# A change to a kernel

A Trainium2 kernel in raw Bass. Each change is traced through the code before it is run; then its result is given, and at the end why.

## The inputs

The reference program's inputs, by name, type and shape:

~~~text
L0_attn_x: float32 [1, 4096, 512]
L0_attn_w_qkv: float32 [1536, 512]
L0_attn_w_swiglu: float32 [4096, 512]
L0_attn_w_out: float32 [512, 2048]
L0_ffn_gate_up_packed: int32 [2816, 64]
L0_ffn_gate_up_scales: float16 [4, 2816]
L0_ffn_down_packed: int32 [512, 176]
L0_ffn_down_scales: float16 [11, 512]
L0_c: float32 [1, 512]
L0_wmod: float32 [512, 3072]
~~~

## The kernel

This version passes the check below. Parts that the changes do not touch are left out, as marked.

~~~python
from contextlib import ExitStack
import concourse.bass as bass
from concourse import mybir
ALU = mybir.AluOpType
ACT = mybir.ActivationFunctionType
F32 = mybir.dt.float32
F16 = mybir.dt.float16
# ... lines 8 to 14 stand in the diff
    DT = D // P
    FT = woutT.shape[0] // P
    I_T = gu_scales.shape[1] // 2
    GU = DT * 2 * I_T * P
    QKV = 3 * DT
    DOWN = I_T * D
    LN_EPS, RMS_EPS, CUM_EPS, FFN_EPS = 1e-5, 1.1920929e-07, 1e-6, 1e-6
    xT_t = xT.rearrange("(c p) s -> p c s", p=P)
    outT_t = outT.rearrange("(c p) s -> p c s", p=P)
    h_dram = nc.dram_tensor("h_scratch", [D, S], F32, kind="Internal").ap()
    x1_dram = nc.dram_tensor("x1_scratch", [D, S], F32, kind="Internal").ap()
    h_t = h_dram.rearrange("(c p) s -> p c s", p=P)
    x1_t = x1_dram.rearrange("(c p) s -> p c s", p=P)
    gu_dram = nc.dram_tensor("gu_scratch", [P, GU], BF16, kind="Internal").ap()
    down_hi_dram = nc.dram_tensor("down_hi_scratch", [P, DOWN], F16, kind="Internal").ap()
    down_lo_dram = nc.dram_tensor("down_lo_scratch", [P, DOWN], BF16, kind="Internal").ap()
    whole = ExitStack()
    with whole:
        def sem(name):
            return whole.enter_context(nc.semaphore(name))
        def keep(name, shape, dt):
            return whole.enter_context(nc.sbuf_tensor(name, shape, dt))
        mod = keep("mod", [P, 24], F32)
        ones = keep("ones", [P, P], F32)
        eps = keep("eps", [P, 3], F32)
        wqkv = keep("wqkv", [P, 2, DT, QKV * P], F16)
        values = wqkv[:].rearrange("p a c n -> p (a c n)")[:, 0:GU].bitcast(BF16)
        H = keep("H", [P, 2, DT, T], F16)
        gu_16 = keep("gu_16", [P, 2 * I_T, DT], F16)
        gu_s = keep("gu_s", [P, 2 * I_T, DT], F32)
        bank = [whole.enter_context(nc.psum_tensor(f"bank{i}", [P, T], F32)) for i in range(8)]
        SA, CA, GA, SB, CB, GB = (slice(DT * i, DT * i + DT) for i in range(6))
        mixer(nc, locals())
        ffn(nc, locals())
# ... lines 49 to 53 left out
def mixer(nc, v):
    P_, T, NB, DT, FT, QKV, S = P, v["T"], v["NB"], v["DT"], v["FT"], v["QKV"], v["S"]
    mod, ones, eps, bank = v["mod"], v["ones"], v["eps"], v["bank"]
    SA, CA, GA = v["SA"], v["CA"], v["GA"]
    GB = v["GB"]
    xT_t, h_t, x1_t = v["xT_t"], v["h_t"], v["x1_t"]
    GU, DOWN = v["GU"], v["DOWN"]
    SB, CB = v["SB"], v["CB"]
    gu_16, gu_s = v["gu_16"], v["gu_s"]
    CUM_EPS = v["CUM_EPS"]
    GU_CHUNKS, DOWN_CHUNKS = 4, 2
    CHUNKS = GU_CHUNKS + DOWN_CHUNKS
    CH = GU // (NB * GU_CHUNKS)
    assert CH * NB * GU_CHUNKS == GU and CH * NB * DOWN_CHUNKS == DOWN
    with ExitStack() as ctx:
        def sb(name, shape, dt):
            return ctx.enter_context(nc.sbuf_tensor(name, shape, dt))
        def sem(name):
            return v["sem"]("a_" + name)
        wqkv = v["wqkv"]
        wsw = sb("wsw", [P, 2, DT, 2 * FT * P], F16)
        wout = sb("wout", [P, 2, FT, DT * P], F16)
        X = sb("X", [P, DT, T], F32)
        H = v["H"]
        K = sb("K", [P, DT, T], F32)
        V = sb("V", [P, DT, T], F32)
        Q = sb("Q", [P, DT, T], F32)
        Y = sb("Y", [P, 2, DT, T], F16)
        SQ = sb("SQ", [P, 2, T], F32)
        RS = sb("RS", [P, T], F32)
        RD = sb("RD", [P, 2, T], F32)
        late = sb("late", [P, 4 * T], F32)
        UG = late[:, 0:2 * T].bitcast(F16).rearrange("p (b h t) -> p b h t", b=2, h=2)
        G = late[:, 2 * T:3 * T]
        XR = late[:, 3 * T:4 * T]
# ... lines 89 to 95 stand in the diff
        SLOT = [0, 1, 0, 1, 0]
        WAVE = {VAR: 0, HSQ: 1, KSQ: 2, QSQ: 3}
        word = sb("word", [P, 2, CH], I32)
        row = sb("row", [P, 2, CH], F16)
        low3 = sb("low3", [P, CH], I32)
# ... lines 101 to 104 left out
        val_hi = sb("val_hi", [P, CH], F16)
        lane = sb("lane", [P, 1], I32)
        shift = sb("shift", [P, 1], I32)
        const_ready = sem("const_ready")
        c_loaded = sem("c_loaded")
# ... lines 110 to 123 stand in the diff
        sq_sum = sem("sq_sum")
        reduced = sem("reduced")
        centred = sem("centred")
        root = sem("root")
        recip = sem("recip")
# ... lines 129 to 135 left out
        qkv_out = sem("qkv_out")
# ... lines 137 to 142 left out
        k_carry = sem("k_carry")
        v_carry = sem("v_carry")
# ... lines 145 to 157 left out
        Y_high = sem("Y_high")
        Y_low = sem("Y_low")
# ... lines 160 to 171 left out
        wide_stored = sem("wide_stored")
        values_loaded = sem("values_loaded")
        gu_scales_loaded, gu_scales_ready = sem("gu_scales_loaded"), sem("gu_scales_ready")
        def tok(b):
            return bass.ds(b * T, T)
# ... lines 177 to 183 stand in the diff
        STAGES = [K[:], V[:], Q[:], Y[:].rearrange("p a c t -> p (a c t)").bitcast(F32).rearrange("p (c t) -> p c t", t=T),
# ... lines 185 to 197 stand in the diff
        def _(sp):
            def load_x(b):
                if not (isinstance(b, int) and b == 0):
                    sp.wait_ge(H_low, DT * b)
                sp.dma_start(X[:], xT_t[:, :, tok(b)]).then_inc(x_loaded, 16)
# ... lines 203 to 205 left out
            def residual(b):
                stored, free, ready = counts(sp, 16 * (b + 1), 16 * DT * b, DT * b + 1)
                sp.wait_ge(h_stored, stored)
                for c in range(DT):
# ... lines 210 to 213 left out
                    sp.dma_start(HR[:], h_t[:, c, tok(b)]).then_inc(res_loaded, 16)
                    sp.wait_ge(x1_ready, ready)
                    sp.dma_start(x1_t[:, c, tok(b)], XR).then_inc(x1_stored, 16)
            def wide_load(b):
# ... lines 218 to 221 left out
                sp.dma_start(K[:], xT_t[:, :, tok(b)]).then_inc(wide_loaded, 16)
                sp.wait_ge(h_stored, 16 * (b + 1))
                sp.dma_start(Q[:], h_t[:, :, tok(b)]).then_inc(wide_loaded, 16)
            def wide_store(b):
                sp.wait_ge(x1_ready, DT * (b + 1))
                sp.dma_start(x1_t[:, :, tok(b)], K[:]).then_inc(wide_stored, 16)
            def load_words(b, k):
                at = (GU_CHUNKS * b + k) * CH if k < GU_CHUNKS else GU + (DOWN_CHUNKS * b + k - GU_CHUNKS) * CH
# ... lines 230 to 235 left out
                sp.dma_start(word[:, k % 2, :], v["packed"][:, bass.ds(at, CH)]).then_inc(words_loaded[k % 2], 16)
                if k >= GU_CHUNKS:
                    if not (isinstance(b, int) and b == 0):
                        sp.wait_ge(decoded, CHUNKS * b)
                    sp.dma_start(row[:, k - GU_CHUNKS, :],
                                 v["down_scales"][:, bass.ds((DOWN_CHUNKS * b + k - GU_CHUNKS) * CH, CH)].to_broadcast([P, CH])
                                 ).then_inc(rows_loaded, 16)
            def store_values(b, k):
                at = (GU_CHUNKS * b + k) * CH if k < GU_CHUNKS else (DOWN_CHUNKS * b + k - GU_CHUNKS) * CH
                counts(sp, at * 2)
                sp.wait_ge(decoded, CHUNKS * b + k + 1)
                at = bass.ds(at, CH)
                if k < GU_CHUNKS:
                    sp.dma_start(v["gu_dram"][:, at], val[:]).then_inc(part_stored, 16)
                else:
                    sp.dma_start(v["down_hi_dram"][:, at], val_hi[:]).then_inc(part_stored, 16)
# ... lines 252 to 279 stand in the diff
                load_words(b, 1)
                if s1:
                    load_x(b + 2)
                elif b == NB - 1:
# ... lines 284 to 293 left out
                for k in range(2, CHUNKS):
# ... lines 295 to 297 left out
                    if not s1 and b == NB - 1 and k == GU_CHUNKS - 1:
                        sp.wait_ge(qkv_done, QKV * NB)
# ... lines 300 to 318 left out
        def _(pe):
            def reduce(kind, b):
                slot = SLOT[kind]
                if kind == MEAN:
                    pe.wait_ge(tile_sum, 3 * (b + 1))
                else:
                    pe.wait_ge(sq_sum, 3 * (4 * b + WAVE[kind] + 1))
                if kind in (HSQ,):
                    pe.wait_ge(centred, DT * (b + 1))
                elif kind == QSQ:
                    pe.wait_ge(root, 4 * b + 2)
                elif kind == KSQ:
                    pe.wait_ge(root, 4 * b + 1)
                elif not (isinstance(b, int) and b == 0):
                    pe.wait_ge(root, 4 * b)
                nc.tensor.matmul(R_BANK[slot][:], ones[:], RS[:], start=True, stop=True).then_inc(reduced, 1)
            def three_pass(out, w, x, kt, last_kt, first=0):
                for k in range(kt):
                    for pw, px in ((0, 0), (1, 0), (0, 1)):
                        mm = nc.tensor.matmul(out, w(pw, k), x(px, k), start=(k == 0 and pw == 0 and px == 0),
                                              stop=(k == kt - 1 and px == 1))
                return mm
            def qkv(b):
# ... lines 342 to 348 stand in the diff
                        if n >= 2:
                            pe.wait_ge(qkv_out, QKV * b + n - 1)
                        elif not (isinstance(b, int) and b == 0):
                            if not (isinstance(b, int) and b == 1):
                                pe.wait_ge((ug_ready, g_silu)[n], FT * (b - 1))
                            pe.wait_ge(qkv_out, QKV * b)
# ... lines 355 to 363 stand in the diff
                if j == 0 and not (isinstance(b, int) and b == 0):
                    pe.wait_ge(res_sum, DT * b)
                for c in range(DT):
                    for pw, px in ((0, 0), (1, 0), (0, 1)):
                        mm = nc.tensor.matmul(O_BANK[c][:], wout[:, pw, j, c * P:(c + 1) * P], UG[:, j % 2, px, :],
# ... lines 369 to 374 stand in the diff
                    for which, out, done, read in ((1, G_BANK, g_done, g_silu), (0, U_BANK, u_done, ug_ready)):
                        if j == 0:
                            if not (isinstance(b, int) and b == 0):
                                pe.wait_ge(read, FT * b)
                            pe.wait_ge(qkv_out, QKV * (b + 2 if s2 else b + 1))
                        else:
                            pe.wait_ge(read, FT * b + j)
                        col = (which * FT + j) * P
                        three_pass(out[:], lambda pw, k: wsw[:, pw, k, col:col + P],
                                   lambda px, k: Y[:, px, k, :], DT, 0).then_inc(done, 1)
                    if s1 and j in (1, 5, 10):
                        reduce({1: MEAN, 5: VAR, 10: HSQ}[j], b + 2)
                    if not s1 and not s2 and j in (3, 7):
                        reduce({3: MEAN, 7: VAR}[j], NB)
                    if j:
                        output(b, j - 1)
                output(b, FT - 1)
            def iteration(b, s2, s1):
                if s2:
# ... lines 394 to 420 stand in the diff
            iteration(NB - 2, True, False)
            iteration(NB - 1, False, False)
        @block.scalar
        def _(act):
            def square(kind, b, src, ready, per, c0=0):
                use = 4 * b + WAVE[kind]
                for c in range(DT):
                    act.wait_ge(ready, per * b + c0 + c + 1)
                    if c >= 2:
                        act.wait_ge(sq_sum, 3 * use + 1)
                    elif not (isinstance(b, int) and b == 0 and kind == VAR):
                        act.wait_ge(sq_sum, 3 * use - 1 + c)
                    nc.scalar.activation(SQ[:, c % 2, :], src[:, c, :], ACT.Square).then_inc(squared, 1)
            def sqrt(kind, b):
                slot = SLOT[kind]
                use = 4 * b + WAVE[kind]
                act.wait_ge(reduced, 5 * b + kind + 1)
                if kind == VAR:
                    if not (isinstance(b, int) and b == 0):
                        act.wait_ge(k_norm, DT * b)
                elif kind == HSQ:
                    if not (isinstance(b, int) and b == 0):
                        act.wait_ge(q_norm, DT * b)
                elif kind == KSQ:
                    act.wait_ge(scaled, DT * (b + 1))
                else:
                    act.wait_ge(hn_ready, DT * (b + 1))
                nc.scalar.activation(RD[:, slot, :], R_BANK[slot][:], ACT.Sqrt,
                                     bias=eps[:, (0 if kind == VAR else 1):(1 if kind == VAR else 2)]).then_inc(root, 1)
            def s1_var(b):
                square(VAR, b, X, centred, DT)
            def s1_h(b):
                square(HSQ, b, X, h_ready, DT)
            def s1_split(b, ready=hn_ready):
                for c in range(DT):
                    act.wait_ge(ready, DT * b + c + 1)
                    if c == 0 and not (isinstance(b, int) and b == 0):
                        act.wait_ge(qkv_done, QKV * b)
                    nc.scalar.activation(H[:, 0, c, :], X[:, c, :], ACT.Copy).then_inc(H_high, 1)
            def copy_out(b, n, dst):
# ... lines 461 to 473 stand in the diff
                for c in range(DT):
                    copy_out(b, DT + c, Q)
                copy_out(b, 2 * DT, V)
                square(QSQ, b, Q, qkv_out, QKV, c0=DT)
                for c in range(1, DT):
                    copy_out(b, 2 * DT + c, V)
            def s2_exp(b):
                for c in range(DT):
                    act.wait_ge(k_norm, DT * b + c + 1)
                    nc.scalar.activation(K[:, c, :], K[:, c, :], ACT.Exp).then_inc(k_exp, 1)
            def s2_exp_q(b):
                for c in range(DT):
                    act.wait_ge(q_norm, DT * b + c + 1)
                    nc.scalar.activation(Q[:, c, :], Q[:, c, :], ACT.Exp, scale=-1.0).then_inc(q_exp, 1)
            def s2_split(b):
# ... lines 489 to 495 stand in the diff
            def silu(b, j):
                act.wait_ge(g_done, FT * b + j + 1)
                if not (isinstance(b, int) and b == 0 and j == 0):
                    act.wait_ge(UG_low, FT * b + j)
                nc.scalar.activation(G, G_BANK[:], ACT.Silu).then_inc(g_silu, 1)
            def high(b, j):
                act.wait_ge(ug_ready, FT * b + j + 1)
                if j >= 2:
                    act.wait_ge(out_used, FT * b + j - 1)
                elif not (isinstance(b, int) and b == 0):
                    act.wait_ge(out_used, FT * b)
                nc.scalar.activation(UG[:, j % 2, 0, :], G, ACT.Copy).then_inc(UG_high, 1)
            def iteration(b, s2, s1):
                if s2:
                    s2_copies(b + 1)
                    sqrt(KSQ, b + 1)
                    sqrt(QSQ, b + 1)
                for j in range(FT):
# ... lines 514 to 520 left out
                    if s1 and j == 6:
                        sqrt(VAR, b + 2)
                    if s1 and j == 9:
                        s1_h(b + 2)
                    if s1 and j == 11:
                        sqrt(HSQ, b + 2)
                    if not s1 and not s2:
                        if j == 5:
                            s1_var(NB)
                        if j == 8:
                            sqrt(VAR, NB)
                    high(b, j)
                    if s1 and j == 14:
                        s1_split(b + 2)
                    if not s1 and not s2 and j == 11:
                        s1_split(NB, h_ready)
# ... lines 537 to 566 stand in the diff
            with act.Fori(1, NB - 2) as b:
                iteration(b, True, True)
            iteration(NB - 2, True, False)
            iteration(NB - 1, False, False)
        @block.gpsimd
        def _(pool):
            def add_squares(kind, b):
# ... lines 574 to 576 left out
                nc.gpsimd.tensor_tensor(RS[:], SQ[:, 0, :], SQ[:, 1, :], ALU.add).then_inc(sq_sum, 1)
                for c in range(2, DT):
                    pool.wait_ge(squared, DT * use + c + 1)
                    pool.wait_ge(sq_sum, 3 * use + c - 1)
                    nc.gpsimd.tensor_tensor(RS[:], RS[:], SQ[:, c % 2, :], ALU.add).then_inc(sq_sum, 1)
            def add_x(b):
# ... lines 583 to 585 left out
                nc.gpsimd.tensor_tensor(RS[:], X[:, 0, :], X[:, 1, :], ALU.add).then_inc(tile_sum, 1)
                for c in range(2, DT):
                    pool.wait_ge(tile_sum, 3 * b + c - 1)
                    nc.gpsimd.tensor_tensor(RS[:], RS[:], X[:, c, :], ALU.add).then_inc(tile_sum, 1)
            def weigh(b):
                for c in range(DT):
                    pool.wait_ge(k_exp, DT * b + c + 1)
                    pool.wait_ge(qkv_out, QKV * (b + 1))
                    nc.gpsimd.tensor_tensor(V[:, c, :], K[:, c, :], V[:, c, :], ALU.mult).then_inc(wv_ready, 1)
            def low(b, j):
                pool.wait_ge(UG_high, FT * b + j + 1)
                nc.gpsimd.tensor_tensor(UG[:, j % 2, 1, :], G, UG[:, j % 2, 0, :], ALU.subtract).then_inc(UG_low, 1)
            def iteration(b, s2, s1):
                if s2:
                    add_squares(KSQ, b + 1)
                    add_squares(QSQ, b + 1)
                for j in range(FT):
                    if s1 and j == 4:
                        add_squares(VAR, b + 2)
                    if s1 and j == 9:
                        add_squares(HSQ, b + 2)
                    if not s1 and not s2 and j == 5:
                        add_squares(VAR, NB)
                    low(b, j)
                    if not s1 and not s2 and j == 1:
                        add_x(NB)
                    if s1 and j == 0:
# ... lines 613 to 643 stand in the diff
            iteration(NB - 2, True, False)
            iteration(NB - 1, False, False)
        @block.vector
        def _(dve):
            def inverse(kind, b):
                n = 4 * b + WAVE[kind] + 1
                dve.wait_ge(root, n)
                nc.vector.reciprocal(RD[:, SLOT[kind], :], RD[:, SLOT[kind], :]).then_inc(recip, 1)
                dve.wait_ge(recip, n)
            def times(dst, a, b_, done):
                nc.vector.tensor_tensor(dst, a, b_, ALU.mult).then_inc(done, 1)
            def s1_centre(b):
                dve.wait_ge(reduced, 5 * b + MEAN + 1)
                for c in range(DT):
                    nc.vector.tensor_tensor(X[:, c, :], X[:, c, :], R_BANK[SLOT[MEAN]][:], ALU.subtract).then_inc(centred, 1)
            def s1_modulate(b, CA=CA, SA=SA):
                dve.wait_ge(squared, DT * (4 * b + WAVE[VAR] + 1))
                for c in range(DT):
                    times(X[:, c, :], X[:, c, :], RD[:, SLOT[VAR], :], scaled)
                for c in range(DT):
                    dve.wait_ge(scaled, DT * b + c + 1)
                    nc.vector.tensor_scalar(X[:, c, :], X[:, c, :], mod[:, CA][:, c:c + 1], mod[:, SA][:, c:c + 1],
                                            ALU.mult, ALU.add).then_inc(h_ready, 1)
# ... lines 667 to 671 left out
            def s1_low(b):
                for c in range(DT):
                    dve.wait_ge(H_high, DT * b + c + 1)
                    nc.vector.tensor_tensor(H[:, 1, c, :], X[:, c, :], H[:, 0, c, :], ALU.subtract).then_inc(H_low, 1)
# ... lines 676 to 681 left out
            def scan(b, buf, which, ready, done, copied):
                for c in range(DT):
# ... lines 684 to 688 left out
                    nc.vector.tensor_tensor_scan(buf[:, c, :], run[:], buf[:, c, :],
                                                 0.0 if first else carry[:, which, c:c + 1],
                                                 ALU.mult, ALU.add).then_inc(done, 1)
# ... lines 692 to 695 left out
            def s2_denominator(b):
                for c in range(DT):
                    dve.wait_ge(k_carry, DT * b + c + 1)
                    nc.vector.tensor_scalar(K[:, c, :], K[:, c, :], CUM_EPS, None, ALU.add).then_inc(k_eps, 1)
                for c in range(DT):
                    dve.wait_ge(k_eps, DT * b + c + 1)
                    dve.wait_ge(q_exp, DT * b + c + 1)
                    nc.vector.scalar_tensor_tensor(K[:, c, :], Q[:, c, :], 1.0, K[:, c, :],
                                                   ALU.add, ALU.mult).then_inc(denominator, 1)
            def s2_invert(b, c):
                dve.wait_ge(denominator, DT * b + c + 1)
                nc.vector.reciprocal(K[:, c, :], K[:, c, :]).then_inc(inverted, 1)
            def s2_y(b):
                for c in range(DT):
                    dve.wait_ge(inverted, DT * b + c + 1)
                    dve.wait_ge(v_carry, DT * b + c + 1)
                    times(V[:, c, :], V[:, c, :], K[:, c, :], y_ready)
            def s2_low(b):
                for c in range(DT):
                    dve.wait_ge(Y_high, DT * b + c + 1)
                    nc.vector.tensor_tensor(Y[:, 1, c, :], V[:, c, :], Y[:, 0, c, :], ALU.subtract).then_inc(Y_low, 1)
# ... lines 717 to 738 left out
            def decode_chunk(b, k):
# ... lines 740 to 749 left out
                nc.vector.scalar_tensor_tensor(t1[:], t1[:], -16.0, t2[:], ALU.add, ALU.add).then_inc(decode[2], 1)
                dve.wait_ge(decode[2], n)
                dve.wait_ge(words_used, n)
                nc.vector.tensor_scalar(t2[:], bit3[:], -0.125, 0.5, ALU.mult, ALU.add).then_inc(decode[3], 1)
# ... lines 754 to 757 left out
                if k < GU_CHUNKS:
                    nc.vector.tensor_tensor(val[:], t1[:], t2[:], ALU.mult).then_inc(decoded, 1)
                else:
                    m = DOWN_CHUNKS * b + k - GU_CHUNKS + 1
                    nc.vector.tensor_tensor(t1[:], t1[:], t2[:], ALU.mult).then_inc(decode[4], 1)
                    dve.wait_ge(decode[4], 2 * m - 1)
                    dve.wait_ge(rows_loaded, 16 * m)
                    nc.vector.tensor_tensor(t1[:], t1[:], row[:, k - GU_CHUNKS, :], ALU.mult).then_inc(decode[4], 1)
# ... lines 766 to 768 left out
                    nc.vector.tensor_tensor(val[:], t1[:], val_hi[:], ALU.subtract).then_inc(decoded, 1)
                dve.wait_ge(decoded, n)
            def iteration(b, s2, s1):
                if s2:
                    inverse(KSQ, b + 1)
                for j in range(FT):
# ... lines 775 to 809 left out
                    if not s1 and not s2:
                        if j == 4:
                            s1_centre(NB)
                        if j == 9:
                            inverse(VAR, NB)
                            s1_modulate(NB, CB, SB)
                        if j == 12:
                            s1_low(NB)
                    if j in (0, 6, 10, 11, 12, 14):
                        decode_chunk(b, (0, 6, 10, 11, 12, 14).index(j))
                if s2:
                    s2_low(b + 1)
                if s1:
# ... lines 823 to 835 stand in the diff
            nc.vector.tensor_copy(shift[:], lane[:]).then_inc(shift_ready, 1)
            dve.wait_ge(shift_ready, 2)
            nc.vector.memset(ones[:], 1.0 / (DT * P)).then_inc(mod_step, 1)
            nc.vector.memset(eps[:, 0:1], v["LN_EPS"]).then_inc(mod_step, 1)
            nc.vector.memset(eps[:, 1:2], v["RMS_EPS"]).then_inc(mod_step, 1)
            nc.vector.memset(eps[:, 2:3], v["FFN_EPS"]).then_inc(mod_step, 1)
# ... lines 842 to 899 stand in the diff
            s2_low(0)
            iteration(0, True, True)
            with dve.Fori(1, NB - 2) as b:
                iteration(b, True, True)
            iteration(NB - 2, True, False)
            iteration(NB - 1, False, False)
def ffn(nc, v):
    T, NB, DT, I_T, GU, D = v["T"], v["NB"], v["DT"], v["I_T"], v["GU"], v["D"]
    mod, ones, eps, bank = v["mod"], v["ones"], v["eps"], v["bank"]
    SB, CB, GB = v["SB"], v["CB"], v["GB"]
    x1_t, outT_t = v["x1_t"], v["outT_t"]
    NSUM = DT - 1
    with ExitStack() as ctx:
        def sb(name, shape, dt):
            return ctx.enter_context(nc.sbuf_tensor("f_" + name, shape, dt))
        def sem(name):
            return v["sem"]("f_" + name)
        DOWN = v["DOWN"]
        gu_s, values = v["gu_s"], v["values"]
# ... lines 919 to 921 left out
        H = [v["H"], sb("H1", [P, 2, DT, T], F16)]
# ... lines 923 to 929 left out
        HH = sb("HH", [P, 3, 2, T], F16)
        Y = sb("Y", [P, DT, T], F32)
        X = sb("X", [P, DT, T], F32)
        EV = bank[0:3]
        R = bank[3]
        O = bank[4:8]
# ... lines 936 to 938 left out
        EV_BANK = [m % 3 for m in range(GROUPS)]
# ... lines 940 to 1009 left out
        def _(pe):
# ... lines 1011 to 1023 left out
            def down(b, j, c):
# ... lines 1025 to 1032 left out
                for w, part in ((down_hi, 0), (down_lo, 0), (down_hi, 1)):
                    mm = nc.tensor.matmul(O[c][:], w[:, col:col + P], HH[:, slot(j), part, :],
# ... lines 1035 to 1038 left out
            def iteration(b, s, prev, nxt):
# ... lines 1040 to 1042 left out
                for j in range(I_T):
                    for m in range(GROUPS):
# ... lines 1045 to 1059 left out
                        for part in range(2):
                            mm = nc.tensor.matmul(EV[EV_BANK[m]][:], values[:, col:col + P], H[s][:, part, g, :],
# ... lines 1062 to 1075 left out
        def _(act):
            def square(k, c, ring, src, ready, done, sums):
                act.wait_ge(ready, DT * k + c + 1)
                if c == 0 and not first(k):
                    act.wait_ge(sums, NSUM * k)
                nc.scalar.activation(ring[:, c, :], src[:, c, :], ACT.Square).then_inc(done, 1)
# ... lines 1082 to 1100 left out
            def split(b, s, c):
                if not first(b - 1):
                    act.wait_ge(group_done, GROUPS * I_T * (b - 1))
                act.wait_ge(scaled, DT * (b - 1) + c + 1)
                nc.scalar.activation(H[s][:, 0, c, :], N[:, c, :], ACT.Identity,
                                     bias=mod[:, SB][:, c:c + 1]).then_inc(H_high, 1)
# ... lines 1107 to 1153 left out
        def _(pool):
            def add(k, n, tiles, rs, done, sums, reduced, reductions):
# ... lines 1156 to 1173 left out
            def half(b, j, which):
# ... lines 1175 to 1204 left out
        def _(dve):
# ... lines 1206 to 1208 left out
            def inverse(k, c, buf, root, recip):
                dve.wait_ge(root, k + 1)
                part = buf[:, c * T // DT:(c + 1) * T // DT]
                nc.vector.reciprocal(part, part).then_inc(recip, 1)
# ... lines 1213 to 1216 left out
            def scale_n(b, c):
                dve.wait_ge(var_recip, DT * b)
                dve.wait_ge(squared, DT * b)
                nc.vector.scalar_tensor_tensor(N[:, c, :], N[:, c, :], mod[:, CB][:, c:c + 1], RV[:],
                                               ALU.mult, ALU.mult).then_inc(scaled, 1)
            def low_n(b, s, c):
                dve.wait_ge(H_high, DT * (b - 1) + c + 1)
                nc.vector.scalar_tensor_tensor(H[s][:, 1, c, :], N[:, c, :], mod[:, SB][:, c:c + 1], H[s][:, 0, c, :],
                                               ALU.add, ALU.subtract).then_inc(H_low, 1)
            def norm_y(b, c):
                dve.wait_ge(y_recip, DT * (b + 1))
                dve.wait_ge(y_squared, DT * (b + 1))
                nc.vector.scalar_tensor_tensor(Y[:, c, :], Y[:, c, :], mod[:, GB][:, c:c + 1], RY[:],
                                               ALU.mult, ALU.mult).then_inc(y_norm, 1)
            def result(b, c):
                dve.wait_ge(res_loaded, 16 * (b + 1))
                dve.wait_ge(y_norm, DT * b + c + 1)
                nc.vector.tensor_tensor(X[:, c, :], X[:, c, :], Y[:, c, :], ALU.add).then_inc(out_ready, 1)
            def take(b, j, m):
# ... lines 1236 to 1239 left out
                nc.vector.scalar_tensor_tensor(a, EV[EV_BANK[m]][:], gu_s[:, which * I_T + j, g:g + 1], a,
                                               ALU.mult, ALU.add).then_inc(by_dve, 1)
            def hidden(b, j):
# ... lines 1243 to 1245 left out
                nc.vector.tensor_tensor(a, a, A[:, slot(j), 2, :], ALU.mult).then_inc(hid_ready, 1)
# ... lines 1247 to 1271 left out
def kernel(L0_attn_x, L0_attn_w_qkv, L0_attn_w_swiglu, L0_attn_w_out, L0_ffn_gate_up_packed,
           L0_ffn_gate_up_scales, L0_ffn_down_packed, L0_ffn_down_scales, L0_c, L0_wmod):
    import numpy as np
    import concourse.bacc as bacc
    from concourse.bass_utils import run_bass_kernel_spmd
    def groups(words):
        out, n = words.shape
        return np.repeat(words.T.reshape(n // 16, 16, out).transpose(1, 0, 2).reshape(16, -1), 8, axis=0)
    gus, dns = np.asarray(L0_ffn_gate_up_scales), np.asarray(L0_ffn_down_scales)
    arrays = {
        "xT": np.asarray(L0_attn_x)[0].T,
        "wqkvT": np.asarray(L0_attn_w_qkv).T,
        "wswT": np.asarray(L0_attn_w_swiglu).T,
        "woutT": np.asarray(L0_attn_w_out).T,
# ... lines 1286 to 1293 stand in the diff
    args = [nc.dram_tensor(name, a.shape, mybir.dt.from_np(a.dtype), kind="ExternalInput").ap() for name, a in arrays.items()]
    D, S = arrays["xT"].shape
    outT = nc.dram_tensor("outT", (D, S), F32, kind="ExternalOutput").ap()
    program(nc, *args, outT)
    r = run_bass_kernel_spmd(nc, [arrays], core_ids=[0])
    return np.ascontiguousarray(r.results[0]["outT"].T)[None]
~~~

## The check

Each version is built for the chip and then run in the instruction-level simulator with its race detector on. The run must end, and the outputs must be finite and agree with the reference within bounds. A version can fail by a data race, a semaphore race, a deadlock, NaN or inf, wrong values, a read of memory that it has not written, or a refusal by the build. The simulator fills memory that was never written with NaN and refuses most reads of bytes that still belong to an earlier tile. The race detector takes semaphore waits and drains, with what follows from them, as order. Queue order serves between TensorE's matmuls and transposes, except in the row-tile case below; on another engine it does not order a compute instruction's write after an earlier compute instruction's read, whatever the distance. It also counts as data races, when nothing orders them, two engines on one PSUM bank and 32-partition quadrant, reads included; two matmuls from different row tiles of one tiling mode into one bank and quadrant; and two Pool instructions in which different Q7 cores both read or both write the same 16 partitions, the cores being counted from each operand's start partition. A wait on an engine's compute instruction covers its earlier compute instructions. Most reads of SBUF or PSUM bytes last written under another tensor's name are refused, padding included.

## Change 1, to the kernel above

~~~diff
--- before.py
+++ after.py
@@ -8,7 +8,7 @@
 BF16 = mybir.dt.bfloat16
 I32 = mybir.dt.int32
 P = 128
-def program(nc, xT, wqkvT, wswT, woutT, packed, gu_scales, down_scales, c_col, wmod, outT):
+def program(nc, xT, wqkvT, wswT, woutT, packed, gu_scales, down_scales, c_row, wmodT, outT):
     D, S = xT.shape
     T = 512
     NB = S // T
@@ -89,7 +89,6 @@
         HR = sb("HR", [P, T], F32)
         run = sb("run", [P, T], BF16)
         carry = sb("carry", [P, 2, DT], F32)
-        cc = sb("cc", [P, 2, DT], F32)
         gtmp = sb("gtmp", [P, 3, 2 * DT], F32)
         U_BANK, G_BANK, R_BANK, O_BANK = bank[0], bank[1], bank[2:4], bank[4:8]
         MEAN, VAR, HSQ, KSQ, QSQ = range(5)
@@ -110,14 +109,13 @@
         wmod_loaded = sem("wmod_loaded")
         c_silu = sem("c_silu")
         mod_summed = sem("mod_summed")
-        mod_copied = sem("mod_copied")
         mod_step = sem("mod_step")
         mod_ready = sem("mod_ready")
         scale_loaded = sem("scale_loaded")
         w_loaded = [sem(f"w_loaded{i}") for i in range(5)]
         w_high = sem("w_high")
-        w_high_pool = sem("w_high_pool")
         w_low = sem("w_low")
+        w_low_pool = sem("w_low_pool")
         x_loaded = sem("x_loaded")
         tile_sum = sem("tile_sum")
         squared = sem("squared")
@@ -177,7 +175,7 @@
         wq_src = v["wqkvT"].rearrange("(c p) n -> p c n", p=P)
         ws_src = v["wswT"].rearrange("(c p) n -> p c n", p=P)
         wo_src = v["woutT"].rearrange("(c p) n -> p c n", p=P)
-        pieces = [(wqkv[:, :, :, n * T:(n + 1) * T], wq_src[:, :, n * T:(n + 1) * T]) for n in range(QKV * P // T)]
+        pieces = [(wqkv[:, :, :, n * T:(n + 1) * T], wq_src[:, :, n * T:(n + 1) * T]) for n in (1, 0, 2)]
         pieces += [(wsw[:, :, :, n * T:(n + 1) * T], ws_src[:, :, n * T:(n + 1) * T]) for n in range(2 * FT * P // T)]
         pieces += [(wout[:, :, n * DT:(n + 1) * DT, :], wo_src[:, n * DT:(n + 1) * DT, :]) for n in range(FT // DT)]
         NQ = QKV * P // T
@@ -185,13 +183,18 @@
                   late[:].rearrange("p (c t) -> p c t", t=T)]
         def stage_of(n):
             return n if n < NQ else NQ + (n - NQ) % 2
-        def stage_uses(n):
+        def by_pool(n):
+            return n >= NQ and stage_of(n) == len(STAGES) - 1
+        def uses(n):
             return sum(1 for m in range(n + 1) if stage_of(m) == stage_of(n))
-        wmod_t = v["wmod"].rearrange("(k p) n -> p k n", p=P)
-        wmod_sb = [wsw[:, 1, :, :].rearrange("p c n -> p (c n)").bitcast(F32),
+        def lows(n):
+            return sum(1 for m in range(n + 1) if by_pool(m) == by_pool(n))
+        first_cols = 2 * DT
+        wmod_sb = [wsw[:, 1, :, :].rearrange("p c n -> p (c n)").bitcast(F32)[:, 0:first_cols * DT * P],
                    wout[:].rearrange("p h c n -> p (h c n)").bitcast(F32)]
-        HALF = 3 * DT * P
-        assert DT * HALF <= DT * FT * P
+        wmod_cols = [range(0, first_cols), range(first_cols, 6 * DT)]
+        assert len(wmod_cols[1]) * DT * P <= DT * FT * P and DT * P <= T
+        c_silu_row = HR[:, 0:DT * P]
         n_wout = len(pieces) - FT // DT
         block = ctx.enter_context(nc.Block())
         @block.sync
@@ -252,28 +255,25 @@
                     sp.dma_start(v["down_lo_dram"][:, at], val[:]).then_inc(part_stored, 16)
             def load_piece(n):
                 if n >= NQ + 2:
-                    sp.wait_ge(w_low, n - 1)
-                if n == n_wout:
-                    sp.wait_ge(mod_summed, 2)
+                    sp.wait_ge(w_low_pool if by_pool(n) else w_low, lows(n) - 1)
                 sp.dma_start(STAGES[stage_of(n)], pieces[n][1]).then_inc(w_loaded[stage_of(n)], 16)
-            def load_wmod(half):
-                for k in range(DT):
-                    sp.dma_start(wmod_sb[half][:, k * HALF:(k + 1) * HALF],
-                                 wmod_t[:, k, half * HALF:(half + 1) * HALF]).then_inc(wmod_loaded, 16)
-            sp.dma_start(cc[:, 0, :], v["c_col"]).then_inc(c_loaded, 16)
+            def load_wmod(part):
+                cols = wmod_cols[part]
+                sp.dma_start(wmod_sb[part], v["wmodT"][:, cols.start:cols.stop, :].rearrange("p n k -> p (n k)")
+                             ).then_inc(wmod_loaded, 16)
+            sp.dma_start(c_silu_row, v["c_row"].to_broadcast([P, DT * P])).then_inc(c_loaded, 16)
             load_x(0)
-            sp.dma_start(gu_16[:], v["gu_scales"]).then_inc(gu_scales_loaded, 16)
             load_wmod(0)
             for n in range(NQ + 2):
                 load_piece(n)
+            sp.dma_start(gu_16[:], v["gu_scales"]).then_inc(gu_scales_loaded, 16)
             store_h(0)
+            load_wmod(1)
             load_x(1)
-            load_wmod(1)
-            for n in range(NQ + 2, n_wout):
+            for n in range(NQ + 2, len(pieces) - 2):
                 load_piece(n)
-            load_piece(n_wout)
             store_h(1)
-            for n in range(n_wout + 1, len(pieces)):
+            for n in range(len(pieces) - 2, len(pieces)):
                 load_piece(n)
             def iteration(b, s1):
                 load_words(b, 0)
@@ -342,7 +342,9 @@
                 pe.wait_ge(H_high, DT * (b + 1))
                 pe.wait_ge(H_low, DT * (b + 1))
                 n = 0
-                for part in (1, 0, 2):
+                for at, part in enumerate((1, 0, 2)):
+                    if isinstance(b, int) and b == 0:
+                        pe.wait_ge(w_low, at + 1)
                     for c in range(DT):
                         out = bank[n % 2]
                         col = (part * DT + c) * P
@@ -355,9 +357,12 @@
                         three_pass(out[:], lambda pw, k: wqkv[:, pw, k, col:col + P],
                                    lambda px, k: H[:, px, k, :], DT, 0).then_inc(qkv_done, 1)
                         n += 1
-                    if part == 0:
+                        if isinstance(b, int) and b == 0 and n in (6, 10):
+                            reduce({6: KSQ, 10: QSQ}[n], b)
+                    if part == 0 and not (isinstance(b, int) and b == 0):
                         reduce(KSQ, b)
-                reduce(QSQ, b)
+                if not (isinstance(b, int) and b == 0):
+                    reduce(QSQ, b)
             def output(b, j):
                 pe.wait_ge(UG_high, FT * b + j + 1)
                 pe.wait_ge(UG_low, FT * b + j + 1)
@@ -369,6 +374,9 @@
                                               start=(j == 0 and pw == 0 and px == 0), stop=(j == FT - 1 and px == 1))
                 mm.then_inc(out_used, 1)
             def swiglu(b, s2, s1):
+                if isinstance(b, int) and b == 0:
+                    pe.wait_ge(w_low, lows(len(pieces) - 2))
+                    pe.wait_ge(w_low_pool, lows(len(pieces) - 1))
                 pe.wait_ge(Y_high, DT * (b + 1))
                 pe.wait_ge(Y_low, DT * (b + 1))
                 for j in range(FT):
@@ -394,27 +402,12 @@
                     qkv(b + 1)
                 swiglu(b, s2, s1)
             pe.wait_ge(const_ready, 1)
-            pe.wait_ge(c_silu, 1)
-            def modulation(half):
-                pe.wait_ge(wmod_loaded, 16 * DT * (half + 1))
-                for n in range(3 * DT):
-                    for k in range(DT):
-                        mm = nc.tensor.matmul(bank[4 + half][:, n:n + 1],
-                                              wmod_sb[half][:, k * HALF + n * P:k * HALF + (n + 1) * P],
-                                              cc[:, 1, k:k + 1], start=(k == 0), stop=(k == DT - 1))
-                mm.then_inc(mod_summed, 1)
             reduce(MEAN, 0)
-            modulation(0)
             reduce(VAR, 0)
             reduce(HSQ, 0)
-            pe.wait_ge(w_low, NQ)
-            pe.wait_ge(w_high, NQ)
             qkv(0)
-            modulation(1)
             for kind in (MEAN, VAR, HSQ):
                 reduce(kind, 1)
-            pe.wait_ge(w_low, len(pieces))
-            pe.wait_ge(w_high_pool, len(pieces) - NQ)
             iteration(0, True, True)
             with pe.Fori(1, NB - 2) as b:
                 iteration(b, True, True)
@@ -461,13 +454,10 @@
                 act.wait_ge(qkv_done, QKV * b + n + 1)
                 nc.scalar.activation(dst[:, n % DT, :], bank[n % 2][:], ACT.Copy).then_inc(qkv_out, 1)
             def s2_copies(b):
-                if isinstance(b, int) and b == 0:
-                    act.wait_ge(w_low, NQ)
-                else:
-                    act.wait_ge(Y_low, DT * b)
-                    act.wait_ge(Y_high, DT * b)
-                    act.wait_ge(k_carry, DT * b)
-                    act.wait_ge(v_carry, DT * b)
+                act.wait_ge(Y_low, DT * b)
+                act.wait_ge(Y_high, DT * b)
+                act.wait_ge(k_carry, DT * b)
+                act.wait_ge(v_carry, DT * b)
                 for c in range(DT):
                     copy_out(b, c, K)
                 square(KSQ, b, K, qkv_out, QKV)
@@ -489,7 +479,7 @@
                 if not (isinstance(b, int) and b == 0):
                     act.wait_ge(u_done, FT * b)
                 else:
-                    act.wait_ge(w_low, len(pieces))
+                    act.wait_ge(w_low, lows(len(pieces) - 2))
                 for c in range(DT):
                     act.wait_ge(y_ready, DT * b + c + 1)
                     nc.scalar.activation(Y[:, 0, c, :], V[:, c, :], ACT.Copy).then_inc(Y_high, 1)
@@ -537,30 +527,50 @@
                 if s2:
                     s2_split(b + 1)
             def split(n):
-                act.wait_ge(w_loaded[n], 16)
-                nc.scalar.activation(pieces[n][0][:, 0], STAGES[n], ACT.Copy).then_inc(w_high, 1)
+                act.wait_ge(w_loaded[stage_of(n)], 16 * uses(n))
+                if n == NQ:
+                    act.wait_ge(mod_summed, first_cols)
+                if n == n_wout:
+                    act.wait_ge(mod_summed, 6 * DT)
+                nc.scalar.activation(pieces[n][0][:, 0], STAGES[stage_of(n)], ACT.Copy).then_inc(w_high, 1)
             act.wait_ge(c_loaded, 16)
-            nc.scalar.activation(cc[:, 1, :], cc[:, 0, :], ACT.Silu).then_inc(c_silu, 1)
+            nc.scalar.activation(c_silu_row, c_silu_row, ACT.Silu).then_inc(c_silu, 1)
             act.wait_ge(const_ready, 1)
             s1_var(0)
             split(0)
+            sqrt(VAR, 0)
+            split(1)
+            split(2)
             act.wait_ge(gu_scales_loaded, 16)
             nc.scalar.activation(gu_s[:], gu_16[:], ACT.Copy).then_inc(gu_scales_ready, 1)
-            sqrt(VAR, 0)
-            split(1)
             s1_h(0)
-            split(2)
+            split(3)
             sqrt(HSQ, 0)
             s1_split(0)
-            s2_copies(0)
-            sqrt(KSQ, 0)
-            sqrt(QSQ, 0)
+            split(4)
+            act.wait_ge(w_low, NQ)
+            for n in range(QKV):
+                copy_out(0, n, (K, Q, V)[n // DT])
+                if n in (1, 2, 5, 6, 9, 11):
+                    split(5 + (1, 2, 5, 6, 9, 11).index(n))
+                if n == DT - 1:
+                    square(KSQ, 0, K, qkv_out, QKV)
+                if n == 2 * DT - 1:
+                    square(QSQ, 0, Q, qkv_out, QKV, c0=DT)
+                if n == 2 * DT:
+                    sqrt(KSQ, 0)
+                if n == 2 * DT + 1:
+                    sqrt(QSQ, 0)
             s2_exp(0)
             s1_var(1)
+            split(11)
             s2_exp_q(0)
             sqrt(VAR, 1)
+            split(12)
             s1_h(1)
+            split(13)
             sqrt(HSQ, 1)
+            split(14)
             s1_split(1)
             s2_split(0)
             iteration(0, True, True)
@@ -613,31 +623,26 @@
                         add_x(b + 2)
                     if s2 and j == 2:
                         weigh(b + 1)
-            def split(n):
-                pool.wait_ge(w_loaded[stage_of(n)], 16 * stage_uses(n))
-                if n == NQ:
-                    pool.wait_ge(mod_summed, 1)
-                nc.gpsimd.tensor_copy(pieces[n][0][:, 0], STAGES[stage_of(n)]).then_inc(w_high_pool, 1)
+            def split_low(n):
+                pool.wait_ge(w_high, n + 1)
+                nc.gpsimd.tensor_tensor(pieces[n][0][:, 1], STAGES[stage_of(n)], pieces[n][0][:, 0],
+                                        ALU.subtract).then_inc(w_low_pool, 1)
             nc.gpsimd.iota(lane[:], pattern=[[0, 1]], base=0, channel_multiplier=1).then_inc(lane_ready, 1)
             add_x(0)
             add_squares(VAR, 0)
             add_squares(HSQ, 0)
-            for n in range(NQ, NQ + 3):
-                split(n)
+            split_low(4)
             add_squares(KSQ, 0)
-            split(NQ + 3)
-            split(NQ + 4)
+            split_low(6)
             add_squares(QSQ, 0)
-            split(NQ + 5)
             add_x(1)
-            split(NQ + 6)
+            split_low(8)
             weigh(0)
-            split(NQ + 7)
             add_squares(VAR, 1)
-            split(NQ + 8)
+            split_low(10)
             add_squares(HSQ, 1)
-            for n in range(NQ + 9, len(pieces)):
-                split(n)
+            split_low(12)
+            split_low(14)
             iteration(0, True, True)
             with pool.Fori(1, NB - 2) as b:
                 iteration(b, True, True)
@@ -823,13 +828,18 @@
                     residual(b)
                 else:
                     wide_residual(b)
-            def split(n):
-                if n < NQ:
-                    dve.wait_ge(w_high, n + 1)
-                else:
-                    dve.wait_ge(w_high_pool, n - NQ + 1)
+            def split_low(n):
+                dve.wait_ge(w_high, n + 1)
                 nc.vector.tensor_tensor(pieces[n][0][:, 1], STAGES[stage_of(n)], pieces[n][0][:, 0],
                                         ALU.subtract).then_inc(w_low, 1)
+            def modulation(part, cols):
+                dve.wait_ge(c_silu, 1)
+                dve.wait_ge(wmod_loaded, 16 * (part + 1))
+                for n in cols:
+                    at = n - wmod_cols[part].start
+                    row_ = wmod_sb[part][:, at * DT * P:(at + 1) * DT * P]
+                    nc.vector.scalar_tensor_tensor(row_, row_, 1.0, c_silu_row, ALU.mult, ALU.mult,
+                                                   accum_out=mod[:, n:n + 1]).then_inc(mod_summed, 1)
             dve.wait_ge(lane_ready, 1)
             nc.vector.tensor_scalar(lane[:], lane[:], 7, 2, ALU.bitwise_and, ALU.logical_shift_left).then_inc(shift_ready, 1)
             dve.wait_ge(shift_ready, 1)
@@ -842,58 +852,61 @@
             nc.vector.memset(run[:], 1.0).then_inc(mod_step, 1)
             dve.wait_ge(mod_step, 5)
             nc.vector.memset(gtmp[:], 0.0).then_inc(const_ready, 1)
-            def modulation(half):
-                dve.wait_ge(mod_summed, half + 1)
-                nc.vector.tensor_copy(mod[:, half * 3 * DT:(half + 1) * 3 * DT], bank[4 + half][:, 0:3 * DT]).then_inc(mod_copied, 1)
-                dve.wait_ge(mod_copied, half + 1)
-                cols = mod[:, (3 * half + 1) * DT:(3 * half + 2) * DT]
-                gate = mod[:, (3 * half + 2) * DT:(3 * half + 3) * DT]
-                n = 5 + 5 * half
+            def add_one(cols):
+                nc.vector.tensor_scalar(cols, cols, 1.0, None, ALU.add).then_inc(mod_step, 1)
+            def clamp(gate, n):
                 sign, size = gtmp[:, 0, 0:DT], gtmp[:, 1, 0:DT]
-                nc.vector.tensor_scalar(cols, cols, 1.0, None, ALU.add).then_inc(mod_step, 1)
                 nc.vector.tensor_scalar(sign, gate, 0.0, 2.0, ALU.is_ge, ALU.mult).then_inc(mod_step, 1)
                 nc.vector.scalar_tensor_tensor(size, gate, -1.0, gate, ALU.mult, ALU.max).then_inc(mod_step, 1)
+                dve.wait_ge(mod_step, n + 2)
+                nc.vector.tensor_scalar(size, size, 0.25, None, ALU.max).then_inc(mod_step, 1)
                 dve.wait_ge(mod_step, n + 3)
-                nc.vector.tensor_scalar(size, size, 0.25, None, ALU.max).then_inc(mod_step, 1)
+                nc.vector.scalar_tensor_tensor(gate, sign, -1.0, size, ALU.add, ALU.mult).then_inc(mod_step, 1)
                 dve.wait_ge(mod_step, n + 4)
-                nc.vector.scalar_tensor_tensor(gate, sign, -1.0, size, ALU.add, ALU.mult).then_inc(mod_step, 1)
-                dve.wait_ge(mod_step, n + 5)
             s1_centre(0)
-            modulation(0)
-            split(0)
+            modulation(0, wmod_cols[0])
+            dve.wait_ge(mod_summed, first_cols)
+            add_one(mod[:, CA])
+            split_low(0)
             inverse(VAR, 0)
+            dve.wait_ge(mod_step, 6)
             s1_modulate(0)
-            split(1)
-            split(2)
+            split_low(1)
+            split_low(2)
             inverse(HSQ, 0)
             s1_norm(0)
             s1_low(0)
-            for n in range(NQ, NQ + 5):
-                split(n)
+            split_low(3)
+            modulation(1, range(2 * DT, 3 * DT))
+            split_low(5)
+            modulation(1, range(3 * DT, 4 * DT))
+            split_low(7)
+            modulation(1, range(4 * DT, 5 * DT))
             inverse(KSQ, 0)
             s2_norm_k(0)
-            modulation(1)
+            modulation(1, range(5 * DT, 6 * DT))
+            dve.wait_ge(mod_summed, 6 * DT)
+            add_one(mod[:, CB])
+            clamp(mod[:, GA], 7)
+            clamp(mod[:, GB], 11)
+            split_low(9)
             inverse(QSQ, 0)
             s2_norm_q(0)
-            split(NQ + 5)
             s1_centre(1)
             scan(0, K, 0, k_exp, k_run, k_carry)
-            split(NQ + 6)
+            split_low(11)
             scan(0, V, 1, wv_ready, v_run, v_carry)
+            inverse(VAR, 1)
+            s1_modulate(1)
             keep_last(0, K, 0, k_run, k_carry)
             keep_last(0, V, 1, v_run, v_carry)
-            split(NQ + 7)
-            inverse(VAR, 1)
-            s1_modulate(1)
+            split_low(13)
             s2_denominator(0)
-            split(NQ + 8)
-            s2_invert(0, 0)
-            s2_invert(0, 1)
             inverse(HSQ, 1)
             s1_norm(1)
-            for n in range(NQ + 9, len(pieces)):
-                split(n)
+            s2_invert(0, 0)
             s1_low(1)
+            s2_invert(0, 1)
             s2_invert(0, 2)
             s2_invert(0, 3)
             s2_y(0)
@@ -1286,8 +1299,8 @@
         "packed": np.concatenate([groups(np.asarray(L0_ffn_gate_up_packed)), groups(np.asarray(L0_ffn_down_packed))], axis=1),
         "gu_scales": gus.reshape(gus.shape[0], -1, P).transpose(2, 1, 0),
         "down_scales": dns.reshape(1, -1),
-        "c_col": np.asarray(L0_c).reshape(-1, P).T,
-        "wmod": np.asarray(L0_wmod),
+        "c_row": np.asarray(L0_c),
+        "wmodT": np.asarray(L0_wmod).T.reshape(-1, P, L0_wmod.shape[0]).transpose(1, 0, 2),
     }
     arrays = {name: np.ascontiguousarray(a) for name, a in arrays.items()}
     nc = bacc.Bacc("TRN2", target_bir_lowering=False, num_devices=1)
~~~

### Trace

1. Hunks in order.
- `program` takes `c_row, wmodT`. `cc`, `mod_copied` and `w_high_pool` go; `w_low_pool` comes.
- QKV pieces are ordered (1, 0, 2). `uses`, `lows`, `by_pool`, new `wmod_sb` views and `c_silu_row` in `HR` appear.
- SP: new waits in `load_piece`, two whole wmod DMAs, `gu_scales` later, `load_wmod(1)` before `load_x(1)`.
- PE: per-part `w_low` waits, KSQ/QSQ reductions inside `qkv(0)`, waits in `swiglu(0)`, matmul modulation removed.
- ACT: all 15 high splits, with the b=0 copies unrolled.
- Pool: low splits of stage 4. DVE: the other low splits, modulation by `accum_out`, `add_one`, `clamp`.
- Host: `c_row` and `wmodT` arrays.

2. Sizes. `mod` has 24 columns, so DT=4, D=512, QKV=12, NQ=3. The j values reach 14 and the decode and `wout` sizes fit FT=16: 8 wsw pieces (3..10) and 4 wout pieces (11..14), 15 in all, `n_wout`=11. `by_pool` holds for 4,6,8,10,12,14. DVE takes 0,1,2,3,5,7,9,11,13, so `lows(13)`=9 and `lows(14)`=6. The emitted `split_low` calls are exactly these sets in ascending order.

3. Are stages reloaded too early? Load 5 waits `w_low`>=4 (piece 3, same stage); load 6 waits `w_low_pool`>=1 (piece 4); load 11 waits `w_low`>=7 (piece 9); load 14 waits pool>=5 (piece 12). Each low pass waited `w_high, n + 1`, and ACT increments `w_high` in order 0..14, so the high read is covered too. `w_loaded` waits are 16*uses, and no second load of a stage is in flight during the first wait.

4. Do the wmod views fit? `wsw[:,1]` holds 16384 fp16 = 8192 fp32; part 0 uses 8*512=4096. `wout` holds 8192 fp32; part 1 uses 16*512=8192, exactly full. The host array is [128,24,512], with element (p,n,k)=wmod[k,n*128+p], so the product with silu(c) summed over k gives `mod[p,n]`. The multiply by 1.0 and the row product are fp32 SBUF operands starting at partition 0, so the different-quadrant hang of the Trainium skill's VectorE page does not apply. The accumulator's sum is the builder's `accum_out` semantics, whose rule is not printed; the exact in-place output is elementwise. `c_row` relies on L0_c being a (1,512) array, consistent with the batch-1 input.

5. Could wmod be overwritten before use? Part 0 lies in the low half of wsw. ACT's split(3) writes the high half and waits `mod_summed`>=8; DVE waits 8 before its own lows; Pool's piece 4 waits `w_high`>=5, behind that wait. Part 1 lies in wout: split(11) waits 24, DVE waits 24 before `add_one(CB)`, and Pool's 12 waits `w_high`>=13. No write is loose.

6. `wmod_loaded` is shared by two DMAs, and the Trainium skill's DMA page warns about exactly that. Can part 1 help meet the wait for 16? SP issues `load_wmod(1)` after `store_h(0)`. The body of `store_h` is left out, but it stores h, which DVE produces after `modulation(0)` has waited; `s1_modulate(0)` stands below it. On that basis the first wait is met by part 0 alone. The next wait is for the total of 32.

7. `HR` is reused for c. DMA, then ACT Silu behind `c_loaded`, then DVE reads behind `c_silu`. The first residual DMA into `HR` follows load 13 on SP, which waited `w_low`>=8 (piece 11), later on DVE than every modulation. The reads are therefore covered.

8. `mod_step` arithmetic. Five memsets give 5; `add_one(CA)` gives 6, waited before `s1_modulate(0)`. `add_one(CB)` gives 7. clamp(GA,7): 8, 9, wait 9, 10, wait 10, gate 11, wait 11. Does the second clamp overwrite `sign` while gate reads it? The context line `dve.wait_ge(mod_step, n + 4)` now stands after the gate write, equal to 11. clamp(GB,11) runs to 15 and waits 15. The gtmp memset is ordered through `const_ready`, PE's reduction and `reduced`.

9. PE in qkv(0). Part 1 is piece 0, needing `w_low`>=1; part 0 is piece 1; part 2 is piece 2. After six groups, KSQ waits `sq_sum`>=9 and root>=1. ACT squares K after copy 3, needing `qkv_done` 4 from PE. After ten groups, QSQ waits `sq_sum`>=12 and root>=2; ACT squares Q after copy 7, needing eight groups. sqrt(KSQ) follows copy 8 and needs reduced 4; sqrt(QSQ) follows copy 9 and needs reduced 5, which PE issues after group 10 without needing copy 9. The `reduced` and `root` orders are unchanged. The reductions use banks 2 and 3 and qkv uses 0 and 1; QSQ into bank 2 follows HSQ's sqrt.

10. ACT's first K copy overwrites a stage. `act.wait_ge(w_low, NQ)` covers DVE's reads of K, V and Q. Copies land as K, Q, V, matching parts 1, 0, 2.

11. Deadlock walk. Split 5 (after copy 1) needs load 5, hence DVE low 3, reached without later copies. Split 6 needs Pool low 4, placed before KSQ sums. Split 7 needs low 5, whose w_high 6 is already out. Split 8 needs Pool low 6, just after KSQ sums. Split 9 needs low 7, w_high 8, out after copy 5. Split 10 needs Pool low 8, behind add_x(1), which needs reduced 5 and load_x(1); both arrive before copy 11 must finish.

12. Tail. DVE low 9, norm_q and s1_centre(1) precede the scan; s1_var(1) needs centred 8, Pool sums follow weigh(0), and k_exp is already issued. Split 11 needs low 9. Split 12 needs Pool low 10, after VAR sums. Split 13 needs store_h(1) (s1_modulate(1) is now before low 13) and low 11. Split 14 needs Pool low 12, after the HSQ sums, which s1_h(1) feeds. Then s1_split(1) needs norm(1), and DVE passes low 13 at w_high 14. No cycle appears.

13. First real uses of the last stages. Y is written by `s2_split(0)` after `w_low`>=9. `late` is written by silu, after `g_done`, after PE waits `w_low_pool`>=6; UG and XR come later still. These waits cover weights in wsw and wout as well.

14. Moving `keep_last` behind `s1_modulate(1)` touches X and RD on one side and carry on the other; `s2_denominator` still waits `k_carry`. Some scan waits are left out and unchanged.

15. Weighing. No fault followed from the printed lines. The riskiest new access is the wmod overlay in wsw/wout, closed by `mod_summed` 8 and 24; beside it stand the shared `wmod_loaded` and the `accum_out` semantics. The forecast is a pass.

Verdict before the run: it passes the check (chance of passing: 86 in 100).

### Result

The version passed the check.

## Why change 1 passed

A near version read memory that it had not written, or went out of bounds:

~~~text
RuntimeError: Attempt to read data for sbuf tensor gu_s (id: 12) accessed memory that's uninitialized
~~~

From that version to this one:

~~~diff
--- before.py
+++ after.py
@@ -542,4 +542,6 @@
             split(1)
             split(2)
+            act.wait_ge(gu_scales_loaded, 16)
+            nc.scalar.activation(gu_s[:], gu_16[:], ACT.Copy).then_inc(gu_scales_ready, 1)
             s1_h(0)
             split(3)
~~~

The easiest place to break was the scale conversion, which the change moves. The added lines are `act.wait_ge(gu_scales_loaded, 16)` and `nc.scalar.activation(gu_s[:], gu_16[:], ACT.Copy).then_inc(gu_scales_ready, 1)`. The near version differs only by lacking these two. Its DMA fills `gu_16`, but nothing in the printed code writes `gu_s`. Its message names `gu_s` as uninitialized. The likely reader is ScalarE's `take` in `ffn`. The deciding rule is the checker's refusal of never-written bytes, shown by the message.

Here the copy writes all of `gu_s`, and its wait holds it until `gu_16` has landed. The Trainium skill's DMA page says that only the full count of 16 means that all data has landed. The wait cannot hang: SP issues the scale DMA after `for n in range(NQ + 2)`, whose pieces 0 to 4 skip the `n >= NQ + 2` wait, and before `store_h(0)`, so it does not depend on the later `s1_h(0)`.

The borrowed weight buffers also hold: `mod_summed` reaches `first_cols`, 8, before piece 3 is split, and `6 * DT`, 24, before piece 11 is.

On a chip. No chip run of this version is shown, and a pass in the simulator leaves that open.

The trace in hindsight. The forecast rested mainly on steps 3, 5, 9 and 11, whose counts recompute: `lows(13)` is 9, `lows(14)` is 6, load 11 waits for 7, and load 14 waits for 5 on Pool. The trace missed the place where the near version failed: step 1 names the later `gu_scales` load, but no step follows `gu_16` into `gu_s`. Step 6 rests on the left-out body of `store_h`, step 11 on the left-out waits of `add_x`, step 14 on unseen scan and `keep_last` lines, and step 2 infers `FT` as 16. The pass settles step 4's doubt about the `accum_out` sum in the simulator only, and step 6's doubt about the shared `wmod_loaded` likewise.

To carry over. When a change moves or reorders a load with a separate conversion step, check that the conversion itself is still issued, waits for the load's full count, and writes the buffer that later code reads, not only the staging buffer.
